# A change to a kernel

A Trainium2 kernel in raw Bass. Each change is traced through the code before it is run; then its result is given, and at the end why.

## The inputs

From the reference program:

~~~python
kernel_name = 'mk_recurrent_d2_jaxref_r4_d43df7'
~~~

The reference program's inputs, by name, type and shape:

~~~text
L0_attn_x: float32 [4, 2048, 256]
L0_attn_Wk: float32 [256, 256]
L0_attn_Wv: float32 [256, 256]
L0_attn_Wr: float32 [256, 256]
L0_attn_Wo: float32 [256, 256]
L0_attn_time_decay: float32 [256]
L0_attn_time_first: float32 [256]
L0_attn_mix_k: float32 [1, 1, 256]
L0_attn_mix_v: float32 [1, 1, 256]
L0_attn_mix_r: float32 [1, 1, 256]
L0_ffn_W1: float32 [256, 1024]
L0_ffn_b1: float32 [1024]
L0_ffn_W2: float32 [1024, 256]
L0_ffn_b2: float32 [256]
L1_attn_W_DQ: float32 [256, 64]
L1_attn_W_UQ: float32 [64, 256]
L1_attn_W_QR: float32 [64, 128]
L1_attn_W_DKV: float32 [256, 64]
L1_attn_W_UK: float32 [64, 256]
L1_attn_W_UV: float32 [64, 256]
L1_attn_W_KR: float32 [256, 8]
L1_attn_W_O: float32 [256, 256]
L1_ffn_W_r: float32 [256, 256]
L1_ffn_W_k: float32 [256, 256]
L1_ffn_W_v: float32 [256, 256]
L1_ffn_mu_r: float32 [256]
L1_ffn_mu_k: float32 [256]
~~~

## The kernel

This version passes the check below. Parts that the changes do not touch are left out, as marked.

~~~python
from contextlib import ExitStack
import numpy as np
import concourse.bass as bass
import concourse.mybir as mybir
F32 = mybir.dt.float32
F16 = mybir.dt.float16
I32 = mybir.dt.int32
ALU = mybir.AluOpType
ACT = mybir.ActivationFunctionType
P = 128
BATCH, SEQ, DIM = 4, 2048, 256
TOKENS = BATCH * SEQ
KT = DIM // P
CH = 512
NCH = TOKENS // CH
CPB = SEQ // CH
TPC = CH // P
INTER = 1024
MT = INTER // P
HEADS, D_H, D_R, LATENT = 16, 16, 8, 64
D_QK = D_H + D_R
GH = 4
GROUPS = HEADS // GH
VW = 32
KROWS = 4 * D_QK
KEYT = SEQ // P
# ... lines 27 to 29 left out
CLIP = 80.0
INV_SQRT = float(1.0 / np.sqrt(np.float32(D_QK)))
P_MAX = float(np.exp(CLIP * INV_SQRT))
P_MIN = float(np.exp(-CLIP * INV_SQRT))
# ... lines 34 to 37 left out
def layer0(nc, a, x1_d, ident, rows_out, early):
    with ExitStack() as ctx:
        def sb(name, shape, dt=F32):
            return ctx.enter_context(nc.sbuf_tensor(name, shape, dt))
        def sem(name):
            return ctx.enter_context(nc.semaphore(name))
# ... lines 44 to 62 left out
        COLUMNS = HID + 1
# ... lines 64 to 67 left out
        scale = sb("a_scale", [P, COLUMNS])
        unscale = sb("a_unscale", [P, COLUMNS])
# ... lines 70 to 107 left out
        ps_a = ctx.enter_context(nc.psum_tensor("a_ps0", [P, 2, CH], F32))
        ps_b = ctx.enter_context(nc.psum_tensor("a_ps1", [P, 2, CH], F32))
# ... lines 110 to 119 left out
        consts_set = sem("a_consts_set")
# ... lines 121 to 154 left out
        exp_done = sem("a_exp_done")
# ... lines 156 to 172 left out
        def chunks(eng, body):
# ... lines 174 to 178 left out
        with nc.Block() as block:
            @block.sync
            def _(sp):
# ... lines 182 to 206 left out
            def _(pool):
# ... lines 208 to 256 left out
            def _(act):
# ... lines 258 to 290 left out
                def exponential(n, i):
                    e = (e_new, e_old, e_bonus)[i]
                    act.wait_ge(arg_done, 3 * KT * n + KT * (i + 1))
                    nc.scalar.activation(e[:], e[:], ACT.Exp, scale=k_negated if e is e_old else k_unscale).then_inc(exp_done, 1)
                def hidden(n, m):
                    act.wait_ge(hid_mm, MT * n + m + 1)
                    act.wait_ge(hid_low, MT * n + m + 1)
                    nc.scalar.activation(hid[:, m % RING, :], ps_a[:, m % 2, :], ACT.Relu, bias=b_1[:, m:m + 1],
                                         scale=hid_scale).then_inc(hid_done, 1)
                def hidden_high(n, m):
                    act.wait_ge(hid_done, MT * n + m + 1 + 1)
                    nc.scalar.activation(hid_half[:, 0, m], hid[:, m % RING], ACT.Copy).then_inc(hid_high, 1)
                def reciprocal(n):
# ... lines 304 to 306 left out
                    nc.scalar.activation(out_den[:], out_den[:], ACT.Exp, scale=-1.0).then_inc(rden_done, 1)
# ... lines 308 to 332 left out
                for i, (t, column, loaded) in enumerate(((raw_1, W1, ffn_loaded[0]), (raw_2, W2, ffn_loaded[1]), (b_1[:], HID, small_loaded),
                                                         (raw_o, WO, raw_o_loaded))):
                    act.wait_ge(loaded, 16)
# ... lines 336 to 343 left out
                nc.scalar.activation(decay[:], decay[:], ACT.Exp).then_inc(decay_exp, 1)
# ... lines 345 to 354 left out
                def body(b, c, left):
# ... lines 356 to 360 left out
                    nc.scalar.activation(rwkv_half[:, 0], rwkv[:], ACT.Copy).then_inc(rwkv_high, 1)
# ... lines 362 to 368 left out
            def _(dve):
                for counts_from_one in (bonus_done, rwkv_done, gate_in_done, prod_done):
                    dve.sem_inc(counts_from_one, 1)
# ... lines 372 to 378 left out
                def normalise(n, c, first=False):
# ... lines 380 to 406 left out
                def keys(n):
                    dve.wait_ge(state_set, 3 * n + 3)
                    dve.wait_ge(k_done, n + 1)
                    for k in range(KT):
                        nc.vector.tensor_tensor_scan(mx[:, k, 1:CH + 1], decay[:, k:k + 1].to_broadcast([P, CH]),
                                                     ps_b[:, k, :], mx[:, k, 0:1], ALU.add, ALU.max).then_inc(mx_done, 1)
                    dve.wait_ge(mx_done, KT * n + KT)
                    nc.vector.tensor_tensor(dist[:], ps_b[:], mx[:, :, 0:CH], ALU.subtract).then_inc(dist_done, 1)
# ... lines 415 to 424 left out
                def states(n):
                    dve.wait_ge(exp_done, 3 * n + 1)
                    dve.wait_ge(v_done, n + 1)
                    nc.vector.scalar_tensor_tensor(new_v[:], ps_c[:], unscale[:, WV:WV + 1], e_new[:], ALU.mult, ALU.mult).then_inc(new_done, 1)
                    dve.wait_ge(exp_done, 3 * n + 2)
# ... lines 430 to 436 left out
                    dve.wait_ge(exp_done, 3 * n + 3)
                    dve.wait_ge(rwkv_done, n + 1)
                    dve.wait_ge(scan_done, 2 * KT * n + 2 * KT)
                    nc.vector.scalar_tensor_tensor(out_num[:], ps_c[:], unscale[:, WV:WV + 1], e_bonus[:], ALU.mult, ALU.mult).then_inc(bonus_done, 1)
# ... lines 441 to 455 left out
                def scales(group, steps):
                    nc.vector.tensor_scalar(power[:, group].bitcast(I32), bound[:, group].bitcast(I32), 0x7F800000, None,
                                            ALU.bitwise_and).then_inc(bound_done, 1)
                    dve.wait_ge(bound_done, steps + 1)
                    nc.vector.reciprocal(scale[:, group], power[:, group]).then_inc(bound_done, 1)
                    dve.wait_ge(bound_done, steps + 2)
                    nc.vector.tensor_scalar(scale[:, group], scale[:, group], F16_TARGET, None, ALU.mult).then_inc(scale_done, 1)
# ... lines 463 to 484 left out
                nc.vector.tensor_scalar(unscale[:, WR:VAL], power[:, WR:VAL], 1.0 / (F16_TARGET * XN_SCALE), None, ALU.mult).then_inc(bound_done, 1)
                nc.vector.tensor_scalar(key_scale[:], scale[:, WK:WV], XN_SCALE, None, ALU.mult).then_inc(bound_done, 1)
# ... lines 487 to 499 left out
                nc.vector.tensor_scalar(unscale[:, W1:W2], power[:, W1:W2], 1.0 / (F16_TARGET * XN_SCALE), None, ALU.mult).then_inc(bound_done, 1)
# ... lines 501 to 509 left out
                nc.vector.tensor_tensor(unscale[:, W1:W2], unscale[:, W1:W2], scale[:, HID:COLUMNS], ALU.mult).then_inc(consts_done, 1)
# ... lines 511 to 523 left out
                def body(b, c, left):
# ... lines 525 to 549 left out
                    dve.wait_ge(x1_stored[c % 2], 16 * (b * (CPB // 2) + c // 2) + 16)
                    nc.vector.scalar_tensor_tensor(x1[c % 2][:], ps_out, unscale[:, WO:HID], gate[:], ALU.mult, ALU.mult).then_inc(prod_done, 1)
# ... lines 552 to 555 left out
            def _(pe):
                pe.sem_inc(out_done, 1)
                def products(ps, pairs, first=True, last=True):
                    steps = [(l[h], r[g]) for l, r in pairs for h, g in ((0, 0), (0, 1), (1, 0))]
                    for i, (l, r) in enumerate(steps):
                        mm = nc.tensor.matmul(ps, l, r, start=(first and i == 0), stop=(last and i == len(steps) - 1))
                    return mm
# ... lines 563 to 570 left out
                def project(ps, w, c):
                    now, old = slice(1, CH + 1), slice(0, CH)
# ... lines 573 to 577 left out
                def projections(n, c, between=None):
# ... lines 579 to 581 left out
                    project(ps_a, w_r, c).then_inc(r_done, 1)
# ... lines 583 to 585 left out
                    project(ps_b, w_k, c).then_inc(k_done, 1)
# ... lines 587 to 605 left out
                pe.wait_ge(consts_set, 4)
                pe.wait_ge(squares_done, VAL)
                nc.tensor.matmul(ps_a[:, 0, 0:VAL], ones[:], sums[:, 0:VAL], start=True, stop=True).then_inc(sums_done, 1)
# ... lines 609 to 623 left out
                def body(b, c, left):
# ... lines 625 to 636 left out
                    for j in range(TPC):
                        mm = products(ps_out[:, j, :], [(halves(rwkv_half, k, slice(j * P, (j + 1) * P)), halves(w_o, k)) for k in range(KT)])
                    mm.then_inc(out_done, 1)
                    if left >= 1:
                        ffn(n + 1)
                chunks(pe, body)
def scratch(nc):
    def dram(name, shape, dt=F32):
# ... lines 645 to 657 stand in the diff
        self.last = ctx.enter_context(nc.sbuf_tensor("rows_out1", [P, TPC, DIM], F32))
        self.stored = [ctx.enter_context(nc.semaphore(f"rows_stored{i}")) for i in range(2)]
    def add(self, ctx, nc):
        self.slots = (ctx.enter_context(nc.sbuf_tensor("rows_out0", [P, TPC, DIM], F32, side="right")), self.last)
class Scales:
    def __init__(self, ctx, nc):
        self.score = ctx.enter_context(nc.sbuf_tensor("score_scale", [P, 1], F32))
        self.attn = ctx.enter_context(nc.sbuf_tensor("attn_scale", [P, 1], F32))
        self.out = ctx.enter_context(nc.sbuf_tensor("out_unscale", [P, 1], F32))
        self.w_o = ctx.enter_context(nc.sbuf_tensor("w_o_halves", [P, 2, KT, DIM], F16))
class Early:
    def __init__(self, ctx, nc):
        def sb(name, shape):
            return ctx.enter_context(nc.sbuf_tensor(name, shape, F32, side="right"))
        def sem(name):
            return ctx.enter_context(nc.semaphore(name))
        self.x = sb("rows", [P, CPB, TPC, DIM])
# ... lines 675 to 681 left out
        self.raw_kr = sb("b_rawkr", [P, KT, VW + D_R])
# ... lines 683 to 687 left out
        self.x_loaded = [sem(f"b_x_loaded{i}") for i in range(CPB)]
        self.weights_loaded = sem("b_weights_loaded")
        self.loads = len(self.weights) + 1
    def load_weights(self, sp, a):
        for t, name in self.weights:
            source = a[name]
            if len(t.shape) == 3:
# ... lines 695 to 701 stand in the diff
            return ctx.enter_context(nc.sbuf_tensor(name, shape, dt))
        def sem(name):
            return ctx.enter_context(nc.semaphore(name))
        QW = DIM + 2 * HEADS * D_R
        XS = CPB
# ... lines 707 to 711 left out
        raw_c, raw_q, raw_uk, raw_kr, raw_uv, raw_r, raw_k, raw_o = (t for t, _ in early.weights)
        mixes, weights_loaded = early.mixes, early.weights_loaded
        w_v = sb("b_wv", [P, KT, DIM])
        w_c = sb("b_wc", [P, 2, KT, 4 * LATENT], F16)
        w_q = sb("b_wq", [P, 2, QW], F16)
        w_uk = sb("b_wuk", [P, 2, DIM], F16)
        w_kr = sb("b_wkr", [P, 2, KT, VW + D_R], F16)
        w_uv = sb("b_wuv", [P, 2, DIM], F16)
        w_r = sb("b_wr", [P, 2, KT, DIM], F16)
        w_k = sb("b_wk", [P, 2, KT, DIM], F16)
        cos = sb("b_cos", [P, SEQ])
        sin = sb("b_sin", [P, SEQ])
        DQ, DKV, WQ, WUK, WKR, WUV, WR, WK, WO, X, CQ, CKV, Q, K, ATTN = range(15)
# ... lines 725 to 730 left out
        scale = sb("b_scale", [P, ATTN + 1])
# ... lines 732 to 742 left out
        xn_half = sb("b_xnh", [P, 2, KT, CH], F16)
        diff = sb("b_diff", [P, KT, CH])
        x_r, x_k = (sb(f"b_x{n}", [P, KT, CH]) for n in "rk")
        xr_half, xk_half = (sb(f"b_x{n}h", [P, 2, KT, CH], F16) for n in "rk")
        lat = sb("b_lat", [P, 2, CH], F16)
        q_cos = sb("b_qcos", [P, CH])
        q_sin = sb("b_qsin", [P, CH])
        k_cos = sb("b_kcos", [D_R, CH])
        k_sin = sb("b_ksin", [D_R, CH])
        qc = sb("b_qc", [P, 2, 2, KT, CH], F16)
# ... lines 753 to 759 stand in the diff
        ps_b = ctx.enter_context(nc.psum_tensor("b_ps1", [P, 2, CH], F32))
        ps_c = ctx.enter_context(nc.psum_tensor("b_ps2", [P, 2, CH], F32))
        ps_t = ctx.enter_context(nc.psum_tensor("b_ps3", [P, 2, CH], F32))
        ps_val = ps_a[:].rearrange("p a (j d) -> p (a j) d", d=DIM)
        ps_r = ps_b[:].rearrange("p a (j d) -> p (a j) d", d=DIM)
        ps_kv = ps_c[:].rearrange("p a (j d) -> p (a j) d", d=DIM)
        late_loaded = sem("b_late_loaded")
        stored = [sem(f"b_stored{i}") for i in range(2)]
        consts_set = sem("b_consts_set")
# ... lines 769 to 813 left out
        sig_done = sem("b_sig_done")
        val_done = sem("b_val_done")
        gate_in_done = sem("b_gate_in_done")
        gate_sig_done = sem("b_gate_sig_done")
# ... lines 818 to 824 stand in the diff
        W_C = KT * 2 * LATENT
        normed = ((raw_c[:, :, LEFT], DQ, flat(act_k)[:, 0:W_C].rearrange("p (k n) -> p k n", k=KT)),
                  (raw_c[:, :, RIGHT], DKV, flat(act_k)[:, W_C:2 * W_C].rearrange("p (k n) -> p k n", k=KT)),
                  (raw_uk, WUK, flat(x_k)[:, 0:DIM]), (raw_uv, WUV, flat(x_k)[:, DIM:2 * DIM]),
                  (raw_kr, WKR, x_r[:, :, 0:VW + D_R]), (mixes[:], X, diff[:, :, 0:KT]))
# ... lines 830 to 833 left out
        def chunks(eng, body):
            for b in range(BATCH):
                for c in range(CPB):
                    body(b, c, CPB if b < BATCH - 1 else CPB - 1 - c)
        def count(b, c):
            return b * CPB + c
        def turns(b, c):
            return b * (CPB // 2) + c // 2
        with nc.Block() as block:
            @block.sync
            def _(sp):
                for s in range(2):
                    sp.sem_inc(stored[s], 16)
                for s in range(2):
                    sp.wait_ge(rows_out.stored[s], 16 * NCH // 2 + 16)
                sp.dma_start(x[:, XS - 1], x_v3[XS - 1]).then_inc(x_loaded[XS - 1], 16)
                sp.dma_start(cos[:], a["cos"]).then_inc(late_loaded, 16)
                sp.dma_start(sin[:], a["sin"]).then_inc(late_loaded, 16)
                sp.dma_start(w_v[:], a["W1vT"].rearrange("(k p) n -> p k n", p=P)).then_inc(late_loaded, 16)
                def store(b, c):
# ... lines 854 to 869 stand in the diff
                    n = count(b, c)
                    if left >= XS:
                        sp.wait_ge(xhat_done, TPC * n + TPC)
                        sp.dma_start(x[:, c], x_v3[n + XS]).then_inc(x_loaded[c], 16)
                    store(b, c)
                    if left == CPB - 1:
                        for s in range(2):
                            sp.wait_ge(stored[s], 16 * STORES * CPB // 2 + 16)
                        load_group(sp, d, first, 0, 0)
                chunks(sp, body)
                for s in range(2):
                    sp.wait_ge(stored[s], 16 * STORES * NCH // 2 + 16)
            @block.gpsimd
            def _(pool):
                for counts_from_one in (kr_low, gate_done):
                    pool.sem_inc(counts_from_one, 1)
                pool.memset(half[:], -0.5).then_inc(consts_set, 1)
                pool.memset(zero_col[:], 0.0).then_inc(consts_set, 1)
                pool.memset(ones[:], 1.0).then_inc(consts_set, 1)
                pool.memset(eps[:], LN_EPS).then_inc(consts_set, 1)
                pool.wait_ge(consts_set, 4)
# ... lines 891 to 905 left out
                    pool.wait_ge(xr_high, n + 1)
                    nc.gpsimd.tensor_tensor(xr_half[:, 1], x_r[:], xr_half[:, 0], ALU.subtract).then_inc(xr_low, 1)
                rstd_of(0)
# ... lines 909 to 915 stand in the diff
                xr_low_of(0)
                def body(b, c, left):
                    n, s = count(b, c), c % 2
# ... lines 919 to 926 left out
                    nc.gpsimd.tensor_tensor(kr[:, s, 1, :], k_cos[:], kr[:, s, 0, :], ALU.subtract).then_inc(kr_low, 1)
# ... lines 928 to 931 left out
                    if left >= 1:
                        pool.wait_ge(gate_sig_done, n + 1)
                        pool.wait_ge(rows_out.stored[s], 16 * (NCH // 2 + turns(b, c)) + 16)
                        nc.gpsimd.tensor_tensor(gate[s][:], gate_in[:], gate_sig[:], ALU.mult).then_inc(gate_done, 1)
                chunks(pool, body)
            @block.scalar
            def _(act):
                for counts_from_one in (val_done, sig_done):
                    act.sem_inc(counts_from_one, 1)
# ... lines 941 to 944 left out
                nc.scalar.activation(roots[:], ps_a[:, 0, 0:NORMS], ACT.Sqrt).then_inc(roots_done, 1)
# ... lines 946 to 951 left out
                def xn_of(n, c):
                    s = c % 2
                    if c % CPB == 0:
                        act.wait_ge(consts_set, 2)
# ... lines 956 to 960 left out
                    nc.scalar.activation(xn[:, s, :, 0:1], before, ACT.Copy).then_inc(xn_done, 1)
                    nc.scalar.activation(xn[:, s, :, 1:CH + 1], ps_t[:], ACT.Copy, scale=x_scale).then_inc(xn_done, 1)
                    nc.scalar.activation(xn_half[:, 0], ps_t[:], ACT.Copy, scale=x_scale).then_inc(xn_high, 1)
                def mixed_high(n, first=False):
# ... lines 965 to 967 left out
                    nc.scalar.activation(xk_half[:, 0], x_k[:], ACT.Copy).then_inc(xk_high, 1)
# ... lines 969 to 971 left out
                    nc.scalar.activation(xr_half[:, 0], x_r[:], ACT.Copy).then_inc(xr_high, 1)
                xn_of(0, 0)
                for w, halves, i in parts:
                    nc.scalar.activation(halves[:, 0], w, ACT.Copy, scale=scale[:, i:i + 1]).then_inc(w_high, 1)
                act.wait_ge(scale_done, 1)
                c_factor, q_factor, k_factor, v_factor, r_factor, mix_k_factor = (
# ... lines 978 to 980 left out
                def latents_high(n):
                    for i, f in enumerate((c_factor, ckv_factor)):
                        act.wait_ge(lat_mm, 2 * n + i + 1)
                        nc.scalar.activation(lat[:, i], ps_a[:, i, :], ACT.Copy, scale=f).then_inc(lat_high, 1)
                latents_high(0)
                def body(b, c, left):
                    n, s = count(b, c), c % 2
                    act.wait_ge(k_mm, n + 1)
                    nc.scalar.activation(relu[:], ps_b[:], ACT.Relu, scale=mix_k_factor).then_inc(relu_done, 1)
                    act.wait_ge(stored[s], 16 * STORES * turns(b, c) + 16)
                    act.wait_ge(qc_mm, n + 1)
                    nc.scalar.activation(qc[:, s, 0], ps_c[:], ACT.Copy, scale=q_factor).then_inc(qc_high, 1)
# ... lines 993 to 995 left out
                    nc.scalar.activation(kc[:, s, 0], ps_c[:], ACT.Copy, scale=k_factor).then_inc(kc_high, 1)
                    act.wait_ge(kr_sum, n + 1)
                    nc.scalar.activation(kr[:, s, 0, :], k_cos[:], ACT.Copy).then_inc(kr_high, 1)
                    act.wait_ge(qr_parts, 3 * n + 3)
                    nc.scalar.activation(qr[:, s, 0, :], q_cos[:], ACT.Copy).then_inc(qr_high, 1)
                    act.wait_ge(r_mm, n + 1)
# ... lines 1002 to 1009 stand in the diff
                    act.wait_ge(gate_in_done, n + 1 + 1)
                    nc.scalar.activation(gate_sig[:], gate_in[:], ACT.Sigmoid).then_inc(gate_sig_done, 1)
                chunks(act, body)
            @block.vector
            def _(dve):
                dve.sem_inc(gate_in_done, 1)
# ... lines 1016 to 1022 left out
                def normalise(n, c, first=False):
# ... lines 1024 to 1067 left out
                nc.vector.reciprocal(scale[:], power[:]).then_inc(bound_done, 1)
                nc.vector.tensor_scalar(inverse[:], power[:], 1.0 / F16_TARGET, None, ALU.mult).then_inc(bound_done, 1)
                dve.wait_ge(bound_done, 11)
                nc.vector.tensor_scalar(scale[:], scale[:], F16_TARGET, None, ALU.mult).then_inc(bound_done, 1)
                dve.wait_ge(bound_done, 12)
                for weight, operand, result in ((DQ, X, CQ), (DKV, X, CKV), (WQ, CQ, Q), (WUK, CKV, K), (WKR, X, K)):
                    nc.vector.tensor_scalar(factor[:, weight:weight + 1], inverse[:, weight:weight + 1], inverse[:, operand:operand + 1],
                                            scale[:, result:result + 1], ALU.mult, ALU.mult).then_inc(bound_done, 1)
# ... lines 1076 to 1085 left out
                for j, (w, halves, i) in enumerate(parts):
                    dve.wait_ge(w_high, j + 1)
                    nc.vector.scalar_tensor_tensor(halves[:, 1], w, scale[:, i:i + 1], halves[:, 0], ALU.mult, ALU.subtract).then_inc(w_low, 1)
# ... lines 1089 to 1092 left out
                def body(b, c, left):
# ... lines 1094 to 1117 left out
                    nc.vector.tensor_tensor(qr[:, s, 1, :], q_cos[:], qr[:, s, 0, :], ALU.subtract).then_inc(qr_low, 1)
# ... lines 1119 to 1130 left out
                    if left == 0:
                        dve.wait_ge(gate_sig_done, n + 1)
                        dve.wait_ge(rows_out.stored[s], 16 * (NCH // 2 + turns(b, c)) + 16)
# ... lines 1134 to 1136 left out
            def _(pe):
                pe.wait_ge(consts_set, 3)
                pe.wait_ge(squares_done, NORMS)
                nc.tensor.matmul(ps_a[:, 0, 0:NORMS], ones[:], sums[:], start=True, stop=True).then_inc(sums_done, 1)
# ... lines 1141 to 1146 left out
                def products(ps, pairs, terms=((0, 0), (0, 1), (1, 0))):
                    steps = [(l(h), r(g)) for l, r in pairs for h, g in terms]
                    for i, (l, r) in enumerate(steps):
                        mm = nc.tensor.matmul(ps, l, r, start=(i == 0), stop=(i == len(steps) - 1))
                    return mm
# ... lines 1152 to 1158 left out
                def body(b, c, left):
                    n, s = count(b, c), c % 2
                    pe.wait_ge(val_done, n + 1)
                    pe.wait_ge(xn_low, n + 1)
                    for i, columns in enumerate((LEFT, RIGHT)):
                        channels(ps_a[:, i, :], w_c, xn_half, columns).then_inc(lat_mm, 1)
                    channels(ps_t[0:VW + D_R, 0, :], w_kr, xn_half, slice(None)).then_inc(kr_mm, 1)
# ... lines 1166 to 1185 left out
                    for j in range(TPC):
                        if j == TPC // 2:
                            pe.wait_ge(qc_low, n + 1)
                            for m in range(KT):
                                mm = products(ps_c[:, m, :], [(lambda h: w_uk[:, h, m * P:(m + 1) * P], lambda h: lat[:, 1])], both)
# ... lines 1191 to 1194 left out
                    for j in range(TPC):
                        mm = products(ps_val[:, j, :], [(lambda h: lat[:, 1, j * P:(j + 1) * P], lambda h: w_uv[:, h])], ((0, 0), (0, 1)))
# ... lines 1197 to 1200 left out
                    for j in range(TPC):
                        for k in range(KT):
                            mm = nc.tensor.matmul(ps_kv[:, j, :], act_k[:, k, j * P:(j + 1) * P], w_v[:, k, :],
                                                  start=(k == 0), stop=(k == KT - 1))
# ... lines 1205 to 1211 stand in the diff
        self.k = self.memory[:, 1]
# ... lines 1213 to 1261 stand in the diff
    with ExitStack() as ctx:
        def sb(name, shape, dt=F32):
            return ctx.enter_context(nc.sbuf_tensor(name, shape, dt))
        def sem(name):
            return ctx.enter_context(nc.semaphore(name))
        slots = (first, Operands(ctx, nc, 1))
        probs = sb("c_probs", [P, NPROB, GH, CH])
        o_tok = sb("c_otok", [P, 2, BLOCKS, VW])
        recip = sb("c_recip", [P, 2, BLOCKS])
        o_norm, stored = ahead.o_norm, ahead.o_stored
        ps_a = ctx.enter_context(nc.psum_tensor("c_ps_a", [P, 1, CH], F32))
        ps_b = ctx.enter_context(nc.psum_tensor("c_ps_b", [P, 2, GH - 1, CH], F32))
        ps_o = ctx.enter_context(nc.psum_tensor("c_ps_o", [P, CH], F32))
        qk_done = sem("c_qk_done")
        exp_a_done = sem("c_exp_a_done")
        exp_b_done = sem("c_exp_b_done")
        clip_done = sem("c_clip_done")
        mask_done = sem("c_mask_done")
        pv_done = sem("c_pv_done")
        tok_done = sem("c_tok_done")
        recip_done = sem("c_recip_done")
        norm_done = sem("c_norm_done")
        ot_done = sem("c_ot_done")
        with nc.Block() as block:
# ... lines 1286 to 1301 stand in the diff
                    if group + 2 < BATCH * GROUPS:
                        load_group(sp, d, slots[group % 2], (group + 2) // GROUPS, (group + 2) % GROUPS)
                        for n in range(NCH * group // (BATCH * GROUPS - 2), NCH * (group + 1) // (BATCH * GROUPS - 2)):
                            sp.dma_start(ahead.gate[:, n], token_view(d["gate"])[n]).then_inc(ahead.gate_loaded, 16)
                    if group == BATCH * GROUPS - 2:
# ... lines 1307 to 1315 stand in the diff
                act.load(unscale, score_scale[0:1, 0:1].bitcast(I32))
# ... lines 1317 to 1327 stand in the diff
                    dve.wait_ge(pv_done, ends[e] + 1)
                    nc.vector.transpose(o_tok[:, e % 2].rearrange("p k r -> p (k r)"), ps_o[:]).then_inc(tok_done, 1)
                def reciprocal(e):
                    dve.wait_ge(tok_done, e + 1)
                    nc.vector.reciprocal(recip[:, e % 2], o_tok[:, e % 2, :, D_H]).then_inc(recip_done, 1)
                def normalise(e):
                    dve.wait_ge(recip_done, e + 1)
                    nc.vector.tensor_tensor(o_tok[:, e % 2, :, 0:D_H], o_tok[:, e % 2, :, 0:D_H],
                                            recip[:, e % 2].rearrange("p (k o) -> p k o", o=1).to_broadcast([P, BLOCKS, D_H]),
# ... lines 1337 to 1375 stand in the diff
                                into = ps_b[:, t % 2, j - 1, at:at + w] if j else ps_a[:, 0, at:at + w]
                                mm = nc.tensor.matmul(into, k[rows, hk, kt * P:(kt + 1) * P],
# ... lines 1378 to 1397 stand in the diff
                        scores(t)
                    if t >= LAG:
                        values(t - LAG)
class Ahead:
    SLOTS = 8
    ROWS = 4
    X_ROWS = 6
    OUTS = 4
    def __init__(self, ctx, nc):
        def sb(name, shape):
            return ctx.enter_context(nc.sbuf_tensor(name, shape, F32))
        def sem(name):
            return ctx.enter_context(nc.semaphore(name))
        self.gate = sb("d_gate", [P, NCH, TPC, DIM])
        self.attn = sb("d_attn", [P, self.ROWS, KT, CH])
        self.o_norm = sb("c_onorm", [P, self.OUTS, CH])
        self.o_stored = [sem(f"c_stored{i}") for i in range(self.OUTS)]
        self.x1 = sb("d_x1", [P, self.X_ROWS, TPC, DIM])
        self.gate_loaded = sem("d_gate_loaded")
        self.loaded = [sem(f"d_loaded{i}") for i in range(self.SLOTS)]
def layer1_output(nc, d, scales, ahead, out):
    with ExitStack() as ctx:
        def sb(name, shape, dt=F32):
            return ctx.enter_context(nc.sbuf_tensor(name, shape, dt))
        def sem(name):
# ... lines 1423 to 1428 stand in the diff
        attn_t = sb("d_attn_t", [P, HALVES, 2, KT, CH], F16)
        prod = sb("d_prod", [P, OUT, TPC, DIM])
        ps_o = ctx.enter_context(nc.psum_tensor("d_ps_o", [P, SUMS, TPC, DIM], F32))
        stored = [sem(f"d_stored{i}") for i in range(OUT)]
# ... lines 1433 to 1437 left out
        attn_v, x1_v, out_v = channel_view(d["attn"]), token_view(d["x1"]), token_view(out)
        def attn(s):
            return ahead.attn[:, s] if s < ROWS else more_attn[:, s - ROWS]
# ... lines 1441 to 1447 stand in the diff
                for s in range(X_ROWS, SLOTS):
                    sp.dma_start(x1(s), x1_v[s]).then_inc(loaded[s], 16)
# ... lines 1450 to 1463 stand in the diff
            @block.tensor
            def _(pe):
                for n in range(NCH):
# ... lines 1467 to 1469 left out
                    for j in range(TPC):
                        terms = [(k, h, g) for k in range(KT) for h, g in ((0, 0), (0, 1), (1, 0))]
                        for t, (k, h, g) in enumerate(terms):
                            mm = nc.tensor.matmul(ps_o[:, n % SUMS, j, :], attn_t[:, n % HALVES, h, k, j * P:(j + 1) * P], w_o[:, g, k, :],
                                                  start=(t == 0), stop=(t == len(terms) - 1))
                    mm.then_inc(out_mm, 1)
            @block.scalar
            def _(act):
# ... lines 1478 to 1484 stand in the diff
            @block.vector
            def _(dve):
                def low(n):
                    dve.wait_ge(t_high, n + 1)
                    nc.vector.scalar_tensor_tensor(attn_t[:, n % HALVES, 1], attn(n % SLOTS), scales.attn[:], attn_t[:, n % HALVES, 0],
                                                   ALU.mult, ALU.subtract).then_inc(t_low, 1)
                dve.wait_ge(ahead.gate_loaded, 16 * NCH)
                low(0)
                low(1)
                for n in range(NCH):
# ... lines 1495 to 1497 left out
                    if n >= OUT:
                        dve.wait_ge(stored[n % OUT], 16 * (n // OUT))
                    nc.vector.scalar_tensor_tensor(prod[:, n % OUT], ps_o[:, n % SUMS], scales.out[:], gate[:, n], ALU.mult, ALU.mult).then_inc(prod_done, 1)
                    if n == NCH - 1:
                        dve.wait_ge(prod_done, n + 1)
                        dve.wait_ge(sum_done, n)
                        nc.vector.tensor_tensor(prod[:, n % OUT], prod[:, n % OUT], x1(n % SLOTS), ALU.add).then_inc(sum_done, 1)
# ... lines 1505 to 1511 stand in the diff
    d = scratch(nc)
    with ExitStack() as ctx:
        ident = ctx.enter_context(nc.sbuf_tensor("ident", [P, P], F32))
# ... lines 1515 to 1523 left out
        ahead = Ahead(ctx, nc)
        attention(nc, d, rows_out, scales.score, first, ahead)
        layer1_output(nc, d, scales, ahead, out)
def rotary_tables():
    inv = np.float32(10000.0) ** (-np.arange(0, D_R, 2, dtype=np.float32) / np.float32(D_R))
    ang = np.arange(SEQ, dtype=np.float32)[None, :] * inv.astype(np.float32)[:, None]
# ... lines 1530 to 1532 left out
    return (np.ascontiguousarray(np.tile(t, (HEADS, 1)).astype(np.float32)) for t in (cos, sin))
# ... lines 1534 to 1567 left out
~~~

## The check

Each version is built for the chip and then run in the instruction-level simulator with its race detector on. The run must end, and the outputs must be finite and agree with the reference within bounds. A version can fail by a data race, a semaphore race, a deadlock, NaN or inf, wrong values, a read of memory that it has not written, or a refusal by the build. The simulator fills memory that was never written with NaN and refuses most reads of bytes that still belong to an earlier tile. The race detector takes semaphore waits and drains, with what follows from them, as order. Queue order serves between TensorE's matmuls and transposes, except in the row-tile case below; on another engine it does not order a compute instruction's write after an earlier compute instruction's read, whatever the distance. It also counts as data races, when nothing orders them, two engines on one PSUM bank and 32-partition quadrant, reads included; two matmuls from different row tiles of one tiling mode into one bank and quadrant; and two Pool instructions in which different Q7 cores both read or both write the same 16 partitions, the cores being counted from each operand's start partition. A wait on an engine's compute instruction covers its earlier compute instructions. Most reads of SBUF or PSUM bytes last written under another tensor's name are refused, padding included.

## Change 1, to the kernel above

~~~diff
--- before.py
+++ after.py
@@ -645,13 +645,10 @@
         return nc.dram_tensor(name, shape, dt, kind="Internal").ap()
     return {
         "x1": dram("x1_d", [TOKENS, DIM]),
-        "qc": dram("qc_d", [BATCH, 2, DIM, SEQ], F16),
-        "qr": dram("qr_d", [BATCH, 2, HEADS * D_R, SEQ], F16),
-        "kc": dram("kc_d", [BATCH, 2, DIM, SEQ], F16),
-        "kr": dram("kr_d", [BATCH, 2, D_R, SEQ], F16),
-        "v": dram("v_d", [TOKENS, HEADS * VW]),
+        "qk": dram("qk_d", [BATCH, HEADS, VW, 2, 2, SEQ], F16),
+        "v": dram("v_d", [BATCH, GROUPS, P, KEYT, GH * VW]),
         "gate": dram("gate_d", [TOKENS, DIM]),
-        "attn": dram("attn_d", [DIM, TOKENS]),
+        "attn": dram("attn_d", [HEADS, VW, TOKENS]),
     }
 class RowsOut:
     def __init__(self, ctx, nc):
@@ -695,7 +692,7 @@
                 source = source.rearrange("(k p) n -> p k n", p=P)
             sp.dma_start(t, source).then_inc(self.weights_loaded, 16)
         sp.dma_start(self.mixes[:], a["mixes1"].rearrange("p (m k) -> p m k", m=2)).then_inc(self.weights_loaded, 16)
-STORES = 7
+STORES = 13
 def layer1_projections(nc, a, d, ident, rows_out, early, scales, first):
     with ExitStack() as ctx:
         def sb(name, shape, dt=F32):
@@ -753,7 +750,7 @@
         kc = sb("b_kc", [P, 2, 2, KT, CH], F16)
         qr = sb("b_qr", [P, 2, 2, CH], F16)
         kr = sb("b_kr", [D_R, 2, 2, CH], F16)
-        val = sb("b_val", [P, 2, TPC, HEADS, VW])
+        val = sb("b_val", [P, 2, GROUPS, TPC, GH, VW])
         sig_r = sb("b_sigr", [P, TPC, DIM])
         gate = rows_out.slots
         ps_a = ctx.enter_context(nc.psum_tensor("b_ps0", [P, 2, CH], F32))
@@ -818,7 +815,8 @@
         gate_done = sem("b_gate_done")
         x_v3 = d["x1"].rearrange("(n j p) c -> n p j c", j=TPC, p=P)
         gate_v3 = d["gate"].rearrange("(n j p) c -> n p j c", j=TPC, p=P)
-        val_v3 = d["v"].rearrange("(n j p) c -> n p j c", j=TPC, p=P)
+        content = d["qk"].rearrange("b (m e) r q h t -> b m e r q h t", m=KT)
+        rotary = d["qk"].rearrange("b e r q h t -> b r e q h t")
         LEFT, RIGHT = slice(0, 2 * LATENT), slice(2 * LATENT, 4 * LATENT)
         def flat(t):
             return t[:].rearrange("p k n -> p (k n)")
@@ -854,16 +852,22 @@
                     n, s, t = count(b, c), c % 2, slice(c * CH, (c + 1) * CH)
                     sp.wait_ge(qc_low, n + 1)
                     for h in range(2):
-                        sp.dma_start(d["qc"][b, h, :, t].rearrange("(m p) t -> p m t", p=P), qc[:, s, h]).then_inc(stored[s], 16)
+                        for m in range(KT):
+                            sp.dma_start(content[b, m, :, 0:D_H, 0, h, t], qc[:, s, h, m]).then_inc(stored[s], 16)
                     sp.wait_ge(kr_low, n + 1 + 1)
-                    sp.dma_start(d["kr"][b, :, :, t].rearrange("h p t -> p h t"), kr[:, s]).then_inc(stored[s], 16)
+                    for h in range(2):
+                        sp.dma_start(rotary[b, D_H:D_QK, :, 1, h, t],
+                                     kr[:, s, h:h + 1].to_broadcast([D_R, HEADS, CH])).then_inc(stored[s], 16)
                     sp.wait_ge(kc_low, n + 1)
                     for h in range(2):
-                        sp.dma_start(d["kc"][b, h, :, t].rearrange("(m p) t -> p m t", p=P), kc[:, s, h]).then_inc(stored[s], 16)
+                        for m in range(KT):
+                            sp.dma_start(content[b, m, :, 0:D_H, 1, h, t], kc[:, s, h, m]).then_inc(stored[s], 16)
                     sp.wait_ge(qr_low, n + 1)
-                    sp.dma_start(d["qr"][b, :, :, t].rearrange("h p t -> p h t"), qr[:, s]).then_inc(stored[s], 16)
+                    for h in range(2):
+                        sp.dma_start(d["qk"][b, :, D_H:D_QK, 0, h, t], qr[:, s, h]).then_inc(stored[s], 16)
                     sp.wait_ge(val_done, n + 1 + 1)
-                    sp.dma_start(val_v3[n], val[:, s].rearrange("p j h e -> p j (h e)")).then_inc(stored[s], 16)
+                    sp.dma_start(d["v"][b, :, :, c * TPC:(c + 1) * TPC, :].rearrange("g p m e -> p g m e"),
+                                 val[:, s].rearrange("p g j h e -> p g j (h e)")).then_inc(stored[s], 16)
                     sp.wait_ge(gate_done, n + 1 + 1)
                     sp.dma_start(gate_v3[n], gate[s][:]).then_inc(rows_out.stored[s], 16)
                 def body(b, c, left):
@@ -909,7 +913,7 @@
                 pool.memset(val[:], 0.0).then_inc(consts_set, 1)
                 pool.wait_ge(consts_set, 5)
                 for s in range(2):
-                    pool.memset(val[:, s, :, :, D_H:D_H + 1], 1.0).then_inc(consts_set, 1)
+                    pool.memset(val[:, s].rearrange("p g j h e -> p (g j h) e")[:, :, D_H:D_H + 1], 1.0).then_inc(consts_set, 1)
                 xn_low_of(0, 0)
                 diff_of(0, 0, first=True)
                 rstd_of(1)
@@ -1002,8 +1006,8 @@
                     nc.scalar.activation(sig_r[:], ps_r, ACT.Sigmoid, scale=r_factor).then_inc(sig_done, 1)
                     act.wait_ge(val_mm, n + 1)
                     act.wait_ge(consts_set, 7)
-                    nc.scalar.activation(val[:, s, :, :, 0:D_H].rearrange("p j h e -> p (j h) e"),
-                                         ps_a[:].rearrange("p a (h e) -> p (a h) e", e=D_H), ACT.Copy, scale=v_factor).then_inc(val_done, 1)
+                    nc.scalar.activation(val[:, s, :, :, :, 0:D_H].rearrange("p g j h e -> p g (j h) e"),
+                                         ps_val.rearrange("p j (g h e) -> p g j h e", g=GROUPS, h=GH), ACT.Copy, scale=v_factor).then_inc(val_done, 1)
                     if left >= 1:
                         mixed_high(n + 1)
                         latents_high(n + 1)
@@ -1205,7 +1209,7 @@
                     mm.then_inc(kv_mm, 1)
                 chunks(pe, body)
 class Operands:
-    LOADS = 4 * GH + 1
+    LOADS = GH + 1
     def __init__(self, ctx, nc, slot):
         self.memory = ctx.enter_context(nc.sbuf_tensor(f"c_qk{slot}", [P, 2, 2, SEQ], F16))
         self.q = self.memory[:, 0]
@@ -1213,49 +1217,56 @@
         self.v = ctx.enter_context(nc.sbuf_tensor(f"c_v{slot}", [P, KEYT, GH * VW], F32))
         self.loaded = ctx.enter_context(nc.semaphore(f"c_loaded{slot}"))
 def load_group(sp, d, into, b, g):
-    for h in range(GH):
-        at, head = VW * h, g * GH + h
-        for t, name in ((into.q, "q"), (into.k, "k")):
-            sp.dma_start(t[at:at + D_H], d[name + "c"][b, :, head * D_H:(head + 1) * D_H, :].rearrange("h r t -> r h t")).then_inc(into.loaded, 16)
-        sp.dma_start(into.q[at + D_H:at + D_QK], d["qr"][b, :, head * D_R:(head + 1) * D_R, :].rearrange("h r t -> r h t")).then_inc(into.loaded, 16)
-        sp.dma_start(into.k[at + D_H:at + D_QK], d["kr"][b].rearrange("h r t -> r h t")).then_inc(into.loaded, 16)
-    src = d["v"].rearrange("(b m p) (g e) -> b g p m e", b=BATCH, p=P, g=GROUPS)[b, g]
-    sp.dma_start(into.v[:], src).then_inc(into.loaded, 16)
+    for j in range(GH):
+        sp.dma_start(into.memory[VW * j:VW * j + D_QK], d["qk"][b, g * GH + j, 0:D_QK]).then_inc(into.loaded, 16)
+    sp.dma_start(into.v[:], d["v"][b, g]).then_inc(into.loaded, 16)
 def channel_view(t):
-    return t.rearrange("(k p) (n t) -> n p k t", p=P, t=CH)
+    return t.rearrange("(k e) r (n t) -> n k e r t", k=KT, t=CH)[:, :, :, 0:D_H]
 def token_view(t):
     return t.rearrange("(n j p) c -> n p j c", j=TPC, p=P)
 def attention(nc, d, rows_out, score_scale, first, ahead):
     FULL, D0, D13, D2 = range(4)
-    DIAGS = (D0, D13, D2)
     def chunk_steps(c):
         fulls = [(FULL, kt) for kt in range(TPC * c)]
-        out = []
-        for i, kind in enumerate(DIAGS):
-            out += [(kind, TPC * c)] + fulls[len(fulls) * i // 3:len(fulls) * (i + 1) // 3]
-        return out
-    steps = [(g, c, kind, kt) for g in range(BATCH * GROUPS) for c in range(CPB) for kind, kt in chunk_steps(c)]
+        at = len(fulls) // 2
+        return [(D0, TPC * c)] + fulls[:at] + [(D13, TPC * c)] + fulls[at:]
+    steps = []
+    for g in range(BATCH * GROUPS):
+        for c in range(0, CPB, 2):
+            steps += [(g, c, kind, kt) for kind, kt in chunk_steps(c)]
+            steps += [(g, c, D2, TPC * c)]
+            steps += [(g, c + 1, kind, kt) for kind, kt in chunk_steps(c + 1)]
     N = len(steps)
-    starts = [t for t in range(N) if t == 0 or steps[t - 1][:2] != steps[t][:2]]
-    ends = [t - 1 for t in starts[1:]] + [N - 1]
-    end_of = {t: e for e, t in enumerate(ends)}
-    start_of = {t: e for e, t in enumerate(starts)}
     LAG = 3
     TERMS = ((0, 0), (0, 1), (1, 0))
     NPROB = 4
     OUTS = Ahead.OUTS
     BLOCKS = CH // VW
     PARTS = (slice(0, 1), slice(1, GH))
+    HALF = CH // 2
     def pieces(t):
-        _, c, kind, kt = steps[t]
+        g, c, kind, kt = steps[t]
         if kind == D13:
-            return [(kt + 1, 0, CH - P, P), (kt + 3, CH - P, P, CH - P)]
+            return [(c, kt + 1, 0, CH - P, P), (c, kt + 3, CH - P, P, CH - P)]
         if kind == D2:
-            return [(kt + 2, 0, CH - 2 * P, 2 * P)]
-        return [(kt, 0, CH, 0)]
-    def width(t):
-        return CH - 2 * P if steps[t][2] == D2 else CH
-    diagonals = {FULL: (), D0: (0,), D13: (0, CH - P), D2: (0,)}
+            return [(c, kt + 2, 0, HALF, HALF), (c + 1, kt + TPC + 2, HALF, HALF, HALF)]
+        return [(c, kt, 0, CH, 0)]
+    def products(t):
+        now = pieces(t)[:1] if steps[t][2] == D2 else pieces(t)
+        if t and steps[t - 1][2] == D2:
+            return [(t,) + p for p in now] + [(t - 1,) + pieces(t - 1)[1]]
+        return [(t,) + p for p in now]
+    ordered = [(steps[t][0], p[1], t) for t in range(N) for p in products(t)]
+    chunks = BATCH * GROUPS * CPB
+    end_of = {}
+    for g, c, t in ordered:
+        end_of[g * CPB + c] = t
+    ends = [end_of[e] for e in range(chunks)]
+    end_at = {t: e for e, t in end_of.items()}
+    assert len(end_at) == chunks
+    def consumed(t):
+        return t + 2 if steps[t][2] == D2 else t + 1
+    diagonals = {FULL: (), D0: (0,), D13: (0, CH - P), D2: (0, HALF)}
     masks = [0]
     for t in range(N):
         masks.append(masks[-1] + len(diagonals[steps[t][2]]))
@@ -1286,16 +1297,15 @@
             @block.sync
             def _(sp):
                 for s in range(OUTS):
-                    sp.sem_inc(stored[s], 16 * GH)
+                    sp.sem_inc(stored[s], 16)
                 load_group(sp, d, slots[1], 0, 1)
                 for s in range(2):
                     sp.wait_ge(rows_out.stored[s], 16 * NCH + 16)
                 def store(e):
                     b, g, c = e // (GROUPS * CPB), e // CPB % GROUPS, e % CPB
                     sp.wait_ge(ot_done, e + 1)
-                    for h in range(GH):
-                        sp.dma_start(d["attn"][(g * GH + h) * D_H:(g * GH + h + 1) * D_H, b * SEQ + c * CH:b * SEQ + (c + 1) * CH],
-                                     o_norm[VW * h:VW * h + D_H, e % OUTS, :]).then_inc(stored[e % OUTS], 16)
+                    rows = d["attn"][g * GH:(g + 1) * GH, :, b * SEQ + c * CH:b * SEQ + (c + 1) * CH].rearrange("e r t -> (e r) t")
+                    sp.dma_start(rows, o_norm[:, e % OUTS, :]).then_inc(stored[e % OUTS], 16)
                 for group in range(BATCH * GROUPS):
                     for c in range(CPB):
                         store(group * CPB + c)
@@ -1307,9 +1317,10 @@
                         for n in range(ahead.X_ROWS):
                             sp.dma_start(ahead.x1[:, n], token_view(d["x1"])[n]).then_inc(ahead.loaded[n], 16)
                         for t in range(OUTS):
-                            sp.wait_ge(stored[t], 16 * GH * (GROUPS * CPB // OUTS) + 16 * GH)
+                            sp.wait_ge(stored[t], 16 * (GROUPS * CPB // OUTS) + 16)
                         for n in range(ahead.ROWS):
-                            sp.dma_start(ahead.attn[:, n], channel_view(d["attn"])[n]).then_inc(ahead.loaded[n], 16)
+                            for k in range(KT):
+                                sp.dma_start(ahead.attn[:, n, k], channel_view(d["attn"])[n, k]).then_inc(ahead.loaded[n], 16)
             @block.scalar
             def _(act):
                 unscale = act.alloc_register("c_unscale")
@@ -1317,11 +1328,9 @@
                 for t in range(N):
                     act.wait_ge(qk_done, t + 1)
                     if t >= NPROB:
-                        act.wait_ge(pv_done, t - NPROB + 1)
-                    nc.scalar.activation(probs[:, t % NPROB, PARTS[0], 0:width(t)], ps_a[:, :, 0:width(t)],
-                                         ACT.Exp, scale=unscale).then_inc(exp_a_done, 1)
-                    nc.scalar.activation(probs[:, t % NPROB, PARTS[1], 0:width(t)], ps_b[:, t % 2, :, 0:width(t)],
-                                         ACT.Exp, scale=unscale).then_inc(exp_b_done, 1)
+                        act.wait_ge(pv_done, consumed(t - NPROB))
+                    nc.scalar.activation(probs[:, t % NPROB, PARTS[0]], ps_a[:], ACT.Exp, scale=unscale).then_inc(exp_a_done, 1)
+                    nc.scalar.activation(probs[:, t % NPROB, PARTS[1]], ps_b[:, t % 2], ACT.Exp, scale=unscale).then_inc(exp_b_done, 1)
             @block.vector
             def _(dve):
                 def to_tokens(e):
@@ -1337,39 +1346,38 @@
                                             ALU.mult).then_inc(norm_done, 1)
                 def to_channels(e):
                     dve.wait_ge(norm_done, e + 1)
-                    dve.wait_ge(stored[e % OUTS], 16 * GH * (e // OUTS) + 16 * GH)
+                    dve.wait_ge(stored[e % OUTS], 16 * (e // OUTS) + 16)
                     nc.vector.transpose(o_norm[:, e % OUTS, :], o_tok[:, e % 2].rearrange("p k r -> p (k r)")).then_inc(ot_done, 1)
                 def clip(t):
-                    for part, exp_done in zip(PARTS, (exp_a_done, exp_b_done)):
-                        dve.wait_ge(exp_done, t + 1)
-                        tile = probs[:, t % NPROB, part, 0:width(t)]
-                        nc.vector.tensor_scalar(tile, tile, P_MAX, P_MIN, ALU.min, ALU.max).then_inc(clip_done, 1)
-                for t in range(N + LAG + 4):
-                    for after, task in ((0, to_tokens), (1, reciprocal), (2, normalise), (3, to_channels)):
-                        if t - LAG - after in end_of:
-                            task(end_of[t - LAG - after])
+                    dve.wait_ge(exp_b_done, t + 1)
+                    tile = probs[:, t % NPROB].rearrange("p h q -> p (h q)")
+                    nc.vector.tensor_scalar(tile, tile, P_MAX, P_MIN, ALU.min, ALU.max).then_inc(clip_done, 1)
+                for t in range(N + LAG + 3):
+                    for after, task in ((-1, to_tokens), (0, reciprocal), (1, normalise), (2, to_channels)):
+                        if t - LAG - after in end_at:
+                            task(end_at[t - LAG - after])
                     if t < N:
                         clip(t)
             @block.gpsimd
             def _(pool):
                 for t in range(N):
                     for at in diagonals[steps[t][2]]:
-                        pool.wait_ge(clip_done, 2 * t + 2)
+                        pool.wait_ge(clip_done, t + 1)
                         tile = probs[:, t % NPROB, :, at:at + P]
                         pool.affine_select(out=tile, in_=tile, compare_op=ALU.is_ge, fill=0.0, base=0,
                                            pattern=[[0, GH], [1, P]], channel_multiplier=-1).then_inc(mask_done, 1)
             @block.tensor
             def _(pe):
                 def scores(t):
-                    g, c, _, _ = steps[t]
+                    g = steps[t][0]
                     q, k = slots[g % 2].q, slots[g % 2].k
-                    if t in start_of and c == 0:
+                    if t == 0 or steps[t - 1][0] != g:
                         pe.wait_ge(slots[g % 2].loaded, 16 * Operands.LOADS * (g // 2 + 1))
                     if t >= 2:
                         pe.wait_ge(exp_b_done, t - 1)
                     if t >= 1:
                         pe.wait_ge(exp_a_done, t)
-                    for kt, at, w, first_query in pieces(t):
+                    for c, kt, at, w, first_query in pieces(t):
                         for i, (hk, hq) in enumerate(TERMS):
                             for j in range(GH):
                                 rows = slice(VW * j, VW * j + D_QK)
@@ -1378,20 +1386,25 @@
                                                       q[rows, hq, c * CH + first_query:c * CH + first_query + w],
                                                       start=(i == 0), stop=(i == len(TERMS) - 1), tile_position=(VW * j, 0))
                     mm.then_inc(qk_done, 1)
+                opened = []
                 def values(t):
-                    g, c, _, _ = steps[t]
-                    if t in start_of and start_of[t] >= 1:
-                        pe.wait_ge(tok_done, start_of[t])
+                    g = steps[t][0]
+                    v = slots[g % 2].v
                     if masks[t + 1] > masks[t]:
                         pe.wait_ge(mask_done, masks[t + 1])
                     else:
-                        pe.wait_ge(clip_done, 2 * t + 2)
-                    v, todo = slots[g % 2].v, pieces(t)
-                    for i, (kt, at, w, first_query) in enumerate(todo):
+                        pe.wait_ge(clip_done, t + 1)
+                    for step, c, kt, at, w, first_query in products(t):
+                        e = g * CPB + c
+                        opens = len(opened) == e
+                        if opens:
+                            opened.append(t)
+                            if e:
+                                pe.wait_ge(tok_done, e)
                         for j in range(GH):
                             mm = nc.tensor.matmul(ps_o[j * VW:(j + 1) * VW, first_query:first_query + w], v[:, kt, j * VW:(j + 1) * VW],
-                                                  probs[:, t % NPROB, j, at:at + w], start=(t in start_of),
-                                                  stop=(t in end_of and i == len(todo) - 1), tile_position=(0, j * VW))
+                                                  probs[:, step % NPROB, j, at:at + w], start=opens, stop=(t == ends[e]),
+                                                  tile_position=(0, j * VW))
                     mm.then_inc(pv_done, 1)
                 for t in range(N + LAG):
                     if t < N:
@@ -1423,6 +1436,7 @@
             return ctx.enter_context(nc.semaphore(name))
         SLOTS, ROWS, X_ROWS = ahead.SLOTS, ahead.ROWS, ahead.X_ROWS
         OUT, HALVES, SUMS = 4, 4, 4
+        LOADS = 16 * (KT + 1)
         w_o, gate, loaded = scales.w_o, ahead.gate, ahead.loaded
         more_attn = sb("d_more_attn", [P, SLOTS - ROWS, KT, CH])
         more_x1 = sb("d_more_x1", [P, SLOTS - X_ROWS, TPC, DIM])
@@ -1441,7 +1455,7 @@
         def x1(s):
             return ahead.x1[:, s] if s < X_ROWS else more_x1[:, s - X_ROWS]
         def batch_stored(batches):
-            return 16 * GH * (batches * GROUPS * CPB // ahead.OUTS) + 16 * GH
+            return 16 * (batches * GROUPS * CPB // ahead.OUTS) + 16
         with nc.Block() as block:
             @block.sync
             def _(sp):
@@ -1450,14 +1464,16 @@
                 for s in range(ahead.OUTS):
                     sp.wait_ge(ahead.o_stored[s], batch_stored(SLOTS // CPB))
                 for s in range(ROWS, SLOTS):
-                    sp.dma_start(attn(s), attn_v[s]).then_inc(loaded[s], 16)
+                    for k in range(KT):
+                        sp.dma_start(attn(s)[:, k], attn_v[s, k]).then_inc(loaded[s], 16)
                 for s in range(ahead.OUTS):
                     sp.wait_ge(ahead.o_stored[s], batch_stored(BATCH))
                 for n in range(NCH):
                     sp.wait_ge(sum_done, n + 1)
                     sp.dma_start(out_v[n], prod[:, n % OUT]).then_inc(stored[n % OUT], 16)
                     if n + SLOTS < NCH:
-                        sp.dma_start(attn(n % SLOTS), attn_v[n + SLOTS]).then_inc(loaded[n % SLOTS], 16)
+                        for k in range(KT):
+                            sp.dma_start(attn(n % SLOTS)[:, k], attn_v[n + SLOTS, k]).then_inc(loaded[n % SLOTS], 16)
                         sp.dma_start(x1(n % SLOTS), x1_v[n + SLOTS]).then_inc(loaded[n % SLOTS], 16)
                 for s in range(OUT):
                     sp.wait_ge(stored[s], 16 * NCH // OUT)
@@ -1478,7 +1494,7 @@
                 attn_scale = act.alloc_register("d_attn_scale")
                 act.load(attn_scale, scales.attn[0:1, 0:1].bitcast(I32))
                 for n in range(NCH):
-                    act.wait_ge(loaded[n % SLOTS], 32 * (n // SLOTS) + 32)
+                    act.wait_ge(loaded[n % SLOTS], LOADS * (n // SLOTS + 1))
                     if n >= HALVES:
                         act.wait_ge(out_mm, n - HALVES + 1)
                     nc.scalar.activation(attn_t[:, n % HALVES, 0], attn(n % SLOTS), ACT.Copy, scale=attn_scale).then_inc(t_high, 1)
@@ -1505,7 +1521,7 @@
             @block.gpsimd
             def _(pool):
                 for n in range(NCH - 1):
-                    pool.wait_ge(loaded[n % SLOTS], 32 * (n // SLOTS) + 32)
+                    pool.wait_ge(loaded[n % SLOTS], LOADS * (n // SLOTS + 1))
                     pool.wait_ge(prod_done, n + 1)
                     nc.gpsimd.tensor_tensor(prod[:, n % OUT], prod[:, n % OUT], x1(n % SLOTS), ALU.add).then_inc(sum_done, 1)
 def build(nc, a, out):
~~~

### Trace

1. Hunks in order.
- Scratch: `qk` replaces qc/qr/kc/kr; `v` and `attn` change layout.
- `STORES` 7 → 13; `val` gains a GROUPS axis; `content` and `rotary` views are added and `val_v3` removed.
- `store(b, c)`: more DMAs on `stored[s]`.
- Pool ones-memset and the ScalarE write of `val`: new patterns.
- `LOADS` becomes GH + 1, and `load_group` is rewritten.
- Attention steps: D2 is shared by chunks c and c+1; `products` and `consumed` are new, and `ends` is computed anew.
- Attention SP: one store per chunk, and attn loads split by k.
- ScalarE exp at full width; one clip per step; tasks one iteration earlier; Pool wait rescaled; PE `values` rewritten.
- Output layer: `batch_stored`, split attn loads, `LOADS` = 48.

2. Store count. Per chunk: qc 2×2 = 4, kr 2, kc 4, qr 2, v 1, total 13 = `STORES`. `stored[s]` begins at 16. For n=0, ScalarE waits 16·13·0+16 = 16; for n=2, 224; for n=15 (turn 7), 1472. The final SP wait is 16·13·8+16 = 1680, which equals 16 plus eight turns. Counts agree. The Trainium skill says only the full count proves that several DMAs sharing a semaphore have landed, and these waits demand the full issued count before the slot's next turn is issued.

3. DRAM contents. `qk` is [b, head, r, q/k, half, t]. `content[b, m, :, 0:D_H, 0, h, t]` is [8,16,512], 65536 elements, from `qc[:, s, h, m]` of [128,512]: partition e·16+r goes to head m·8+e, row r. `rotary[b, D_H:D_QK, :, 1, h, t]` is [8,16,512], and the source `kr[:, s, h:h+1].to_broadcast([D_R, HEADS, CH])` has the same shape, with a repeated source, not a repeated destination. qr gives [16,8,512] from 128 rows. `load_group` reads rows 0:24 of all four (q/k, half) pairs: rows 0..15 come from content, 16..23 from rotary. Rows 24..31 are never written, but they are not read either, since scores use `slice(VW * j, VW * j + D_QK)`. Does a [8,16,512] view against [128,512] matter? Element counts and order match and the SBUF side's partitions are dim 0 alone; whether the builder demands equal rank is not shown.

4. `val`. The destination slice is [P,4,(4·4),16] with j step 128 and h step 32, so (j h) merges cleanly. The source is `ps_val.rearrange("p j (g h e) -> p g j h e")`: g step 64, j 256, h 16, e 1. Both iterate g, j, h, e over 1024 elements, and head = 4g+h fits. The source has four free dims, or three once h and e merge; the Trainium skill describes an operand as a start address with a 4-D set of step/count pairs, so this is within it. Ranks differ again, only in how j and h are written. The ones column is rewritten for 64 entries per slot; `consts_set` still reaches 7.
The v store is [128,4,4,128] on both sides, and `load_group` reads [128,16,128] for (b, g). All of `val` was set by the memset, so columns 17..31 are zero, not unwritten.

5. Step list. c0: D0, D13, D2, steps 0–2. c1: D0, F, F, D13, F, F, steps 3–8. c2: D0, four F, D13, four F, D2, steps 9–19. c3: 14 steps, 20–33. A group has 34 steps. D2 pieces for c=0: (0, key 2, columns 0..255, queries 256..511) and (1, key 6, columns 256..511, queries 256..511). Both are right diagonals at 0 and HALF. Each score step fills all 512 columns, so full-width exp and clip read written data.

6. `products`. Step 2 yields only chunk 0's half. Step 3 yields D0 of chunk 1, then step 2's second half using `probs[:, 2]`. `opened` length is 1 at step 3, so D0 opens chunk 1 with start over all 512 columns, each j in its own quadrant; the second product has e=1 while the length is 2, so start is False and it accumulates. Ends: 2, 8, 19, 33, 36, all distinct, so the assert holds. D2 is never the last step of a group, so the carried product uses the same group's v.

7. Is the D2 probs slot overwritten early? Step 6 reuses slot 2 and waits `consumed(2)` = 4, i.e. values(3), the last reader. Masks: values(3) waits `masks[4]`, which includes D2's two. The close is `act.wait_ge(pv_done, consumed(t - NPROB))`.

8. Deadlock. exp(6) needs values(3). PE issues scores(6), then values(3), which needs clip(3), its mask, and `tok_done` 1. `to_tokens(0)` runs at DVE iteration 4 (4−3+1 = 2), before clip(4), and waits values(2). PE issues values(2) after scores(5), which needs exp_a(4), exp_b(3); exp(4) needs values(0). None needs clip(4). At the boundary, end 33 is handled at iteration 35 and 36 at iteration 38; values(36) follows scores(39), which needs exp(38), needing values(34), whose `tok_done` was served at 35. No cycle. The last `to_channels` is at iteration N+4, inside `range(N + LAG + 3)`, whose last value is N+5.

9. DVE write after read on `o_tok[e % 2]`: `to_tokens(e)` overwrites what `to_channels(e-2)` read, and queue order does not serve. `to_channels(e-2)` is issued at ends[e−2]+5, ahead of that iteration's clip. values(ends[e]) waits for clip(ends[e]), so ends[e] − ends[e−2] ≥ 5 is needed. Gaps are 17 (2→19), 25 (8→33), 17 (19→36), 9 (33→42). `to_tokens` waits that pv_done, so the chain holds. `recip` is covered the same way.

10. One clip waits only exp_b(t); exp_a(t) is earlier on ScalarE, so covered. Pool waits `clip_done` t+1, one increment per step. D2's selects touch columns 0..127 and 256..383, with the same cores on the same partitions. ps_o: `to_tokens` reads after the end step, and the next opening waits `tok_done` e, so PE and DVE do not meet in the bank. Scores keep one bank per row tile j.

11. Counts downstream. `slots[..].loaded`: five loads, 80 per group. o_stored: each semaphore has four stores per batch, 16·4+16 = 80, equal to `batch_stored(1)`. The store writes all 128 rows of `o_norm`, every one written by the transpose of a full ps_o. `channel_view` takes 0:D_H, giving partition e·16+r. `loaded[n]`: 2·16+16 = 48; second round 96. Reload follows `sum_done`, which lies behind the attn readers.

12. Weighing: no order, count or index is found broken. The riskiest new access is the carried D2 read at t+1, closed by `consumed`. What remains open is the unequal view ranks in DMA and activation, where elements and order agree. Forecast: the version should pass.

Verdict before the run: it passes the check (chance of passing: 80 in 100).

### Result

The version passed the check. It also gave the right result on a Trainium2 chip.

## Why change 1 passed

A near version produced NaN or inf:

~~~text
NonfiniteError: qk_d has 262144 nan elements, 25%
~~~

From that version to this one:

~~~diff
--- before.py
+++ after.py
@@ -1210,5 +1210,5 @@
                 chunks(pe, body)
 class Operands:
-    LOADS = 2
+    LOADS = GH + 1
     def __init__(self, ctx, nc, slot):
         self.memory = ctx.enter_context(nc.sbuf_tensor(f"c_qk{slot}", [P, 2, 2, SEQ], F16))
@@ -1218,5 +1218,6 @@
         self.loaded = ctx.enter_context(nc.semaphore(f"c_loaded{slot}"))
 def load_group(sp, d, into, b, g):
-    sp.dma_start(into.memory[:], d["qk"][b, g * GH:(g + 1) * GH].rearrange("e r q h t -> (e r) q h t")).then_inc(into.loaded, 16)
+    for j in range(GH):
+        sp.dma_start(into.memory[VW * j:VW * j + D_QK], d["qk"][b, g * GH + j, 0:D_QK]).then_inc(into.loaded, 16)
     sp.dma_start(into.v[:], d["v"][b, g]).then_inc(into.loaded, 16)
 def channel_view(t):
@@ -1254,5 +1255,5 @@
         now = pieces(t)[:1] if steps[t][2] == D2 else pieces(t)
         if t and steps[t - 1][2] == D2:
-            return [(t - 1,) + pieces(t - 1)[1]] + [(t,) + p for p in now]
+            return [(t,) + p for p in now] + [(t - 1,) + pieces(t - 1)[1]]
         return [(t,) + p for p in now]
     ordered = [(steps[t][0], p[1], t) for t in range(N) for p in products(t)]
~~~

The new `qk` scratch pads each head to `VW` = 32 rows, but only 24 are ever stored: `content` fills `0:D_H` and the other two stores fill `D_H:D_QK`. Rows 24 to 31 keep the NaN that the simulator puts in unwritten memory. What keeps this right is the load, `d["qk"][b, g * GH + j, 0:D_QK]`, one per head, together with `LOADS = GH + 1`, which counts four of these plus `v`.

The near version loaded all rows of four heads in one DMA. That region holds 4·32·2·2·2048 = 1048576 elements, and the padding is 8 of every 32 rows: 262144, 25%, exactly the message's figures for `qk_d`. The rule, that the fill is NaN and a non-finite operand is refused, comes from the check and the message. The matmuls use `slice(VW * j, VW * j + D_QK)`, so the padding would not have entered a score; no chip run of the near version is shown.

The reordered `products` return plays no part in that message. In the passing version the carried D2 half is protected by `consumed(t - NPROB)`, and its accumulation by the D0 piece opening the bank over all 512 columns.

The trace in hindsight. The forecast was right. Step 3 decided it: it found rows 24..31 "never written" and noted that `load_group` reads rows 0:24, which is exactly what the near version lacked. Steps 6 and 7 closed the carried D2 half, with values(3) as last reader and `consumed(2)` = 4; step 9's smallest gap, 9, exceeds the 5 needed. One reason is false: step 3 says that the padding rows are not read "since scores use `slice(VW * j, VW * j + D_QK)`". The near version keeps that slice and still failed, because the load itself is a read; only the 24-row load keeps the padding unread. Step 12 named the carried read as riskiest, while the near run broke at the row limit. The pass settles the doubt left in steps 3, 4 and 12 about unequal view ranks in DMAs and the activation: the build accepted them.

To carry over. When a scratch layout gains padding rows, compare the rows that the stores fill with the rows that each load takes; a load of padding that no store has filled fails the check even if no matmul uses it.
